# A change to a kernel

A Trainium2 kernel in raw Bass. Each change is traced through the code before it is run; then its result is given, and at the end why.

## The inputs

From the reference program:

~~~python
kernel_name = 'mk_conv_preact_d1_conv_nhwc1024_a5e183'
_drawn_inputs = setup_inputs
def setup_inputs(seed: int = 0):
    np.random.seed(seed)
    _w = jnp.asarray
    def _rec_inputs():
        import jax
        import jax.numpy as jnp
        _gk = jax.random.key(seed)
        x = -0.0002928 + 1 * jax.random.normal(jax.random.fold_in(_gk, 1), (2, 16, 128, 1024), jnp.float32)
        return x
    x = _rec_inputs()
    def _L0_conv_setup():
        import jax, jax.numpy as jnp
        import numpy as np
        EMBED_DIM = 1024
        NUM_HEADS = 16
        LB_HEADS = 8
        LA_HEADS = 8
        HEAD_DIM = EMBED_DIM // NUM_HEADS
        def _masked_attention(xf, Wq, Wk, Wv, lookahead):
            q = jnp.einsum('bnd,hed->bhne', xf, Wq)
            k = jnp.einsum('bnd,hed->bhne', xf, Wk)
            v = jnp.einsum('bnd,hed->bhne', xf, Wv)
            scale = 1.0 / jnp.sqrt(jnp.asarray(q.shape[-1], q.dtype))
            s = jnp.einsum('bhqe,bhke->bhqk', q, k) * scale
            n = s.shape[-1]
            i = jnp.arange(n)
            mask = i[:, None] <= i[None, :] if lookahead else i[:, None] >= i[None, :]
            s = jnp.where(mask, s, jnp.finfo(s.dtype).min)
            p = jax.nn.softmax(s, axis=-1)
            return jnp.einsum('bhqk,bhke->bhqe', p, v)
        key = jax.random.key(seed)
        ks = jax.random.split(key, 8)
        B, T, F, D = (2, 16, 128, EMBED_DIM)
        def xavier(k, shape):
            fan_out, fan_in = (shape[-2], shape[-1])
            lim = float(np.sqrt(6.0 / (fan_in + fan_out)))
            return jax.random.uniform(k, shape, jnp.float32, -lim, lim)
        return {'x': jax.random.normal(ks[0], (B, T, F, D), jnp.float32), 'Wq_lb': xavier(ks[1], (LB_HEADS, HEAD_DIM, D)), 'Wk_lb': xavier(ks[2], (LB_HEADS, HEAD_DIM, D)), 'Wv_lb': xavier(ks[3], (LB_HEADS, HEAD_DIM, D)), 'Wq_la': xavier(ks[4], (LA_HEADS, HEAD_DIM, D)), 'Wk_la': xavier(ks[5], (LA_HEADS, HEAD_DIM, D)), 'Wv_la': xavier(ks[6], (LA_HEADS, HEAD_DIM, D)), 'Wo': xavier(ks[7], (D, D))}
    _L0_conv_all = _L0_conv_setup()
    _L0_conv_in = {k: v for k, v in _L0_conv_all.items() if k in ('Wq_lb', 'Wk_lb', 'Wv_lb', 'Wq_la', 'Wk_la', 'Wv_la', 'Wo', )}
    del _L0_conv_all
    return {
        "x": x,
        "L0_conv_Wq_lb": _L0_conv_in["Wq_lb"],
        "L0_conv_Wk_lb": _L0_conv_in["Wk_lb"],
        "L0_conv_Wv_lb": _L0_conv_in["Wv_lb"],
        "L0_conv_Wq_la": _L0_conv_in["Wq_la"],
        "L0_conv_Wk_la": _L0_conv_in["Wk_la"],
        "L0_conv_Wv_la": _L0_conv_in["Wv_la"],
        "L0_conv_Wo": _L0_conv_in["Wo"],
    }
def setup_inputs(seed=0):
    import zlib
    import numpy as np
    out = dict(_drawn_inputs(seed))
    spreads = {}
    factors = {}
    for name, (base, spread) in spreads.items():
        noise = np.random.default_rng([zlib.crc32(name.encode()), seed]).standard_normal(out[name].shape)
        drawn = base * np.exp(spread * noise) if base else spread * noise
        out[name] = jnp.asarray(drawn.astype(out[name].dtype))
    for name, factor in factors.items():
        out[name] = (out[name] * factor).astype(out[name].dtype)
    return out
~~~

## The kernel

This version passes the check below. Parts that the changes do not touch are left out, as marked.

~~~python
from contextlib import ExitStack
import concourse.bass as bass
from concourse import mybir
F32 = mybir.dt.float32
F32R = mybir.dt.float32r
BF16 = mybir.dt.bfloat16
ALU = mybir.AluOpType
ACT = mybir.ActivationFunctionType
AX = mybir.AxisListType
P = 128
B = 2
T = 2048
D = 1024
E = 64
HEADS = 8
KINDS = 2
LB, LA = 0, 1
G_HEADS = KINDS * B * HEADS
NC = D // P
NQ = 512
GROUP = 32
GN_EPS = 1e-5
SCALE = float(E) ** -0.5
MASKED = -1.0e30
def reached(eng, sem, value):
    if isinstance(value, int) and value <= 0:
        return
    eng.wait_ge(sem, value)
BLOCKS = 16
PAIR_BLOCKS = 8
V_RAWS = 4
TOK = T // P
V_TILES = PAIR_BLOCKS * (T // NQ)
TILES_KIND = V_TILES + TOK
HALF = T // 2
X_UNITS = 2 * NC
X_SLOTS = 4
X_PLACES = 12
FIRST_ORDER = (0, 1, 4, 5, 2, 3, 6, 7)
def project(nc, xT, wqk, wv, qk_h, qk_l, v_h, v_l):
    with ExitStack() as ctx:
        def sb(name, shape, dt=F32):
            return ctx.enter_context(nc.sbuf_tensor(name, shape, dt))
        def sem(name):
            return ctx.enter_context(nc.semaphore(name))
# ... lines 46 to 57 left out
        square = sb("square", [P, NC])
# ... lines 59 to 64 left out
        with nc.sbuf_tensor("x_first", [P, X_PLACES - X_SLOTS, HALF], F32) as x_first:
# ... lines 66 to 68 left out
        bank = [ctx.enter_context(nc.psum_tensor(f"proj{n}", [P, NQ], F32)) for n in range(8)]
# ... lines 70 to 96 left out
        def blocks(eng, final, body):
            turns = PAIR_BLOCKS // 2 - final
            with eng.Fori(1, turns) as m:
                for u in range(2):
                    body(2 * m + u, u, True)
            if final:
                for u in range(2):
                    body(2 * turns + u, u, False)
        def tile(b, kind, t):
            return (b * KINDS + kind) * TILES_KIND + t
        def raw(b, kind, n):
            return 2 + (b * KINDS + kind) * PAIR_BLOCKS + n
        def unit(b, h):
            return (h // 2, h % 2) if b == 0 else (h % NC, h // NC)
        def columns(half):
            return slice(half * HALF, (half + 1) * HALF)
        def place(b, h):
            return h % X_PLACES if b == 0 else h % X_SLOTS
        def staged(n):
            return xs[:, n, :] if n < X_SLOTS else x_first[:, n - X_SLOTS, :]
        def loads(b, again, h):
            if b == 0:
                return h // X_PLACES + 1
            return 2 + (again * X_UNITS + h) // X_SLOTS + 1
        def wait_x_low(eng, b, h):
            if b == 0:
                eng.wait_ge(x_low_pool, h + 1)
            elif h % 2 == 0:
                eng.wait_ge(x_low_pool, X_UNITS + h // 2 + 1)
            else:
                eng.wait_ge(x_low_dve, h // 2 + 1)
        block = ctx.enter_context(nc.Block())
        @block.sync
        def _(sp):
            def load_w(src, r):
                reached(sp, w_low, r)
                sp.dma_start(w_raw[:, :], src).then_inc(w_loaded, 16)
            def load_x(b, again, h):
                if b == 0 and h >= X_PLACES:
                    wait_x_low(sp, 0, h - X_PLACES)
                elif b == 1 and h < X_SLOTS:
                    sp.wait_ge(v_low, again * V_RAWS + h + 1)
                elif b == 1 and again:
                    wait_x_low(sp, 1, h - X_SLOTS)
                elif b == 1:
                    sp.wait_ge(x_counted, X_UNITS + h - X_SLOTS + 1)
                c, half = unit(b, h)
                sp.dma_start(staged(place(b, h)), xT[b, c][:, columns(half)]).then_inc(x_loaded[place(b, h)], 16)
            def load_v(b, kind):
                for k in range(V_RAWS):
                    if (b, kind) == (0, LA):
                        sp.wait_ge(x_counted, 2 * X_UNITS - X_SLOTS + k + 1)
                    elif kind == LA:
                        sp.wait_ge(v_low, 2 * V_RAWS + k + 1)
                    else:
                        wait_x_low(sp, b, X_UNITS - X_SLOTS + k)
                    sp.dma_start(xs[:, k, :], wv[kind, k]).then_inc(v_loaded[k], 16)
            def store(high, low, t, n):
                slot = t % 2
                for dst, stage, done, stored in ((high, stage_h, out_high, stored_h), (low, stage_l, out_low, stored_l)):
                    sp.wait_ge(done, n + 1)
                    sp.dma_start(dst, stage[:, slot, :].bitcast(F32)).then_inc(stored[slot], 16)
            def load_later(b, kind, n):
                later = (n + (kind * PAIR_BLOCKS + 2)) % BLOCKS
                load_w(wqk[bass.ds(later, 1)].rearrange("a p d -> (a p) d"), n + raw(b, kind, 0))
            def store_qk(b, kind, n, q, position):
                row = n // 4 * (B * 4) + n % 4 + (kind * 2 * B + b) * 4
                store(*(kept[bass.ds(row, 1), :, q * NQ:(q + 1) * NQ].rearrange("a p t -> (a p) t")
                        for kept in (qk_h, qk_l)), q, position)
# ... lines 166 to 171 left out
                    def one(n, u, more, b=b, kind=kind):
                        if more:
                            load_later(b, kind, n)
                        for q in range(T // NQ):
                            store_qk(b, kind, n, q, n * 4 + tile(b, kind, q))
# ... lines 177 to 205 left out
            for s in (*stored_h, *stored_l):
                sp.wait_ge(s, 16 * (B * KINDS * TILES_KIND // 2))
        def low_x(eng, b, h, done):
            c, half = unit(b, h)
            eng.wait_ge(x_high, b * X_UNITS + h + 1)
            eng.tensor_tensor(xl[:, c, columns(half)], staged(place(b, h)), xh[:, c, columns(half)].bitcast(F32),
                              ALU.subtract).then_inc(done, 1)
        @block.gpsimd
        def _(pool):
            for h in range(X_UNITS):
                low_x(pool, 0, h, x_low_pool)
            for h in range(0, X_UNITS, 2):
                low_x(pool, 1, h, x_low_pool)
        @block.tensor
        def _(pe):
            products = ((wh, xh), (wh, xl), (wl, xh))
            def product(t, c, of):
                u, q = t // 4, t % 4
                for w, x in of:
                    last = nc.tensor.matmul(bank[t][:, :], w[:, u, c, :], x[:, c, q * NQ:(q + 1) * NQ],
                                            start=(c == 0 and w is wh and x is xh), stop=(c == NC - 1 and w is wl))
                return last
            def sum_mean(k, chunks):
                pe.wait_ge(channel_ready, k + 1)
                reached(pe, var_ready, k)
                nc.tensor.matmul(bank[7][:, chunks], average[:, :], channel[:, chunks, 0],
                                 start=True, stop=True).then_inc(mean_summed, 1)
            def sum_var(k, chunks):
                pe.wait_ge(spread_ready, k + 1)
                nc.tensor.matmul(bank[7][:, NC + chunks.start:NC + chunks.stop], average[:, :], spread[:, chunks],
                                 start=True, stop=True).then_inc(var_summed, 1)
# ... lines 237 to 256 left out
            def first_blocks_again():
                pe.wait_ge(w_low, raw(1, LB, 0))
                for at, t in enumerate(FIRST_ORDER):
                    pe.wait_ge(out_low, tile(1, LB, 0) - 8 + t + 1)
                    for c in range(NC):
                        if at % 4 == 0:
                            wait_x_low(pe, 1, at // 4 * NC + c)
                        last = product(t, c, products)
                    last.then_inc(tile_done, 1)
            pe.wait_ge(average_ready, 5)
            for b in range(B):
                for kind in range(KINDS):
# ... lines 269 to 288 left out
                    for t in range(TOK):
# ... lines 290 to 304 left out
                        last.then_inc(tile_done, 1)
        def split_block(eng, high, u, r, freed):
            reached(eng, tile_done, freed)
            if high:
                eng.wait_ge(w_loaded, r * 16 + 16)
                eng.activation(wh[:, u, :, :], w_raw[:, :].rearrange("p (c e) -> p c e", c=NC),
                               ACT.Copy).then_inc(w_high, 1)
            else:
                eng.wait_ge(w_high, r + 1)
                eng.tensor_tensor(wl[:, u, :, :], w_raw[:, :].rearrange("p (c e) -> p c e", c=NC),
                                  wh[:, u, :, :].bitcast(F32), ALU.subtract).then_inc(w_low, 1)
        def split_v(eng, high, b, kind):
            reached(eng, tile_done, tile(b, kind, 0))
            for k in range(V_RAWS):
# ... lines 319 to 326 left out
                else:
                    eng.wait_ge(v_high, r * V_RAWS + k + 1)
                    eng.tensor_tensor(vl[:, cs, :], src, vh[:, cs, :].bitcast(F32),
                                      ALU.subtract).then_inc(v_low, 1)
        def high_out(eng, t, n):
            slot = t % 2
            eng.wait_ge(tile_done, n + 1)
            reached(eng, stored_h[slot], n // 2 * 16)
            reached(eng, out_low, n - 1)
            eng.activation(stage_h[:, slot, :], bank[t % 8][:, :], ACT.Copy).then_inc(out_high, 1)
        def low_out(eng, t, n):
            slot = t % 2
            eng.wait_ge(out_high, n + 1)
            reached(eng, stored_l[slot], n // 2 * 16)
            eng.tensor_tensor(stage_l[:, slot, :], bank[t % 8][:, :], stage_h[:, slot, :].bitcast(F32),
                              ALU.subtract).then_inc(out_low, 1)
        def weights_and_tiles(eng, high, b, between):
            part_out = high_out if high else low_out
            for kind in range(KINDS):
                def one(n, u, more, b=b, kind=kind):
                    for q in range(T // NQ):
                        part_out(eng, 4 * u + q, n * 4 + tile(b, kind, q))
                    if more:
                        split_block(eng, high, u, n + raw(b, kind, 0), n * 4 + tile(b, kind, 4))
# ... lines 351 to 366 left out
        AGAIN = {8: (0, 1), 9: (2, 3), 11: (4, 5), 12: (6, 7)}
        @block.scalar
        def _(act):
            def high_x(b, h):
                c, half = unit(b, h)
                if b == 0 and half == 0:
                    act.wait_ge(x_normal, c + 1)
                elif b == 0:
                    act.wait_ge(x_normal_act, c + 1)
                else:
                    act.wait_ge(x_normal, NC + h + 1)
                    act.wait_ge(tile_done, tile(0, LA, V_TILES + (half + 1) * TOK // 2))
                nc.scalar.activation(xh[:, c, columns(half)], staged(place(b, h)), ACT.Copy).then_inc(x_high, 1)
            def root(k, chunks):
                act.wait_ge(var_ready, k + 1)
                nc.scalar.activation(deviation[:, chunks], group_var[:, chunks],
                                     ACT.Sqrt).then_inc(deviation_ready, 1)
            def between_first(kind, at, t):
                if kind == LA and at == "before" and t == 5:
                    root(NC, slice(0, NC))
                if kind == LA and at == "before" and t in AGAIN:
                    for h in AGAIN[t]:
                        high_x(1, h)
            def between_second(kind, at, t):
                if at == "first" and t < 2:
                    for h in range(X_UNITS - 8 + 4 * t, X_UNITS - 4 + 4 * t):
                        high_x(1, h)
            for u in range(2):
                split_block(act, True, u, u, 0)
            for c in range(NC):
                root(c, slice(c, c + 1))
                act.wait_ge(offset_ready, c + 1)
                n = place(0, 2 * c + 1)
                nc.scalar.activation(staged(n), staged(n), ACT.Identity, bias=offset[:, c:c + 1],
# ... lines 401 to 406 left out
        def _(dve):
            def count_x(b, h):
                c, half = unit(b, h)
                n = place(b, h)
                dve.wait_ge(x_loaded[n], 16 * loads(b, False, h))
                for q in range(2):
                    last = nc.vector.bn_stats(stats[:, c, 2 * half + q, :], staged(n)[:, q * NQ:(q + 1) * NQ])
                last.then_inc(x_counted, 1)
            def gather(k, chunks, counted):
                dve.wait_ge(x_counted, counted)
                for c in range(chunks.start, chunks.stop):
                    last = nc.vector.bn_aggr(channel[:, c, :], stats[:, c, :, :])
                last.then_inc(channel_ready, 1)
            def centred(k, chunks):
                dve.wait_ge(mean_summed, k + 1)
                nc.vector.tensor_copy(group_mean[:, chunks], bank[7][:, chunks]).then_inc(dve_step, 1)
                dve.wait_ge(dve_step, 4 * k + 1)
                nc.vector.tensor_tensor(centre[:, chunks], channel[:, chunks, 0], group_mean[:, chunks],
                                        ALU.subtract).then_inc(dve_step, 1)
                dve.wait_ge(dve_step, 4 * k + 2)
                nc.vector.tensor_tensor(square[:, chunks], centre[:, chunks], centre[:, chunks],
                                        ALU.mult).then_inc(dve_step, 1)
                dve.wait_ge(dve_step, 4 * k + 3)
                nc.vector.tensor_tensor(spread[:, chunks], square[:, chunks], channel[:, chunks, 1],
                                        ALU.add).then_inc(spread_ready, 1)
            def variance(k, chunks):
                dve.wait_ge(var_summed, k + 1)
                nc.vector.tensor_scalar(group_var[:, chunks], bank[7][:, NC + chunks.start:NC + chunks.stop], GN_EPS,
                                        None, ALU.add).then_inc(var_ready, 1)
            def inverted(k, chunks):
                dve.wait_ge(deviation_ready, k + 1)
                nc.vector.reciprocal(inverse[:, chunks], deviation[:, chunks]).then_inc(dve_step, 1)
                dve.wait_ge(dve_step, 4 * k + 4)
            def normal_x(b, h):
                c, _ = unit(b, h)
                n = place(b, h)
                dve.wait_ge(x_loaded[n], 16 * loads(b, True, h))
                nc.vector.tensor_scalar(staged(n), staged(n), group_mean[:, c:c + 1], inverse[:, c:c + 1],
                                        ALU.subtract, ALU.mult).then_inc(x_normal, 1)
            def between_first(kind, at, t):
                if kind == LB and at == "before":
# ... lines 448 to 465 left out
            def between_second(kind, at, t):
                if at == "first" and t < 2:
                    for h in range(X_UNITS - 8 + 4 * t, X_UNITS - 4 + 4 * t):
                        if t:
                            normal_x(1, h)
                        if h % 2:
                            low_x(dve, 1, h, x_low_dve)
            nc.vector.memset(average[:, :], 0.0).then_inc(average_ready, 1)
            dve.wait_ge(average_ready, 1)
            for k in range(P // GROUP):
                part = slice(k * GROUP, (k + 1) * GROUP)
                nc.vector.memset(average[part, part], 1.0 / GROUP).then_inc(average_ready, 1)
            for h in range(2):
                count_x(0, h)
# ... lines 480 to 482 left out
            for c in range(NC):
# ... lines 484 to 486 left out
                    count_x(0, 2 * c + 2)
                variance(c, chunk)
                if c + 1 < NC:
                    count_x(0, 2 * c + 3)
                inverted(c, chunk)
                nc.vector.tensor_scalar(offset[:, chunk], group_mean[:, chunk], inverse[:, chunk], -1.0,
                                        ALU.mult, ALU.mult).then_inc(offset_ready, 1)
                normal_x(0, 2 * c)
                if c + 1 < NC:
                    gather(c + 1, slice(c + 1, c + 2), 2 * c + 4)
            weights_and_tiles(dve, False, 0, between_first)
            weights_and_tiles(dve, False, 1, between_second)
STAGES = T // NQ
S_TILES = 40
M_UNITS = 40
AHEAD = 3
M_AHEAD = 23
PAIRS = G_HEADS // 2
RR = T // 16
JP = 8
OP_PIECES = 24
DIAGONAL_SLOT = {2: 4, 3: 17, 0: 22, 1: 30}
SHIFT_SLOT = {2: 6, 3: 19, 0: 24, 1: 32}
LEAVE_SLOT = {3: 0, 0: 7, 1: 12, 2: 24}
DIVIDE_SLOT = {3: 1, 0: 9, 1: 14, 2: 26}
ROUND_SLOT = {("high", 0): 4, ("high", 1): 5, ("low", 0): 6, ("low", 1): 7}
OP_SLOT = {n: (9, 23)[n // 12] + n % 12 for n in range(OP_PIECES)}
ADD_SLOT = {0: 21, 1: 35}
LOAD_TILE = (2, 5, 8, 11, 15)
LOW_DVE = (3,)
LOW_POOL = (0, 1, 2)
WO_UNITS = 16
WO_SLOT = {w: 12 + 3 * w // 2 for w in range(WO_UNITS)}
HIGH_DVE = ()
def score_tile(kind, t):
    s = 0
    while t >= 4 * (s + 1):
        t -= 4 * (s + 1)
        s += 1
    over = t - 4 * s
    qb, j = (s, t) if kind == LB else (STAGES - 1 - s, TOK - 1 - t)
    if over < 0:
        return s, t, qb, j, 0, NQ, None
    if kind == LB:
        return s, t, qb, j, over * P, NQ - over * P, over * P
    return s, t, qb, j, 0, NQ - over * P, NQ - (over + 1) * P
# ... lines 533 to 545 left out
def slots(has_next, has_before):
    plan = []
    for t in range(S_TILES):
        for step, n in (("max", t + M_AHEAD), ("scores", t + AHEAD)):
            if has_next or n < 40:
                plan.append((step, n >= 40, n % 40))
        for step, at_slot in (("diagonal", DIAGONAL_SLOT), ("shift", SHIFT_SLOT)):
# ... lines 553 to 559 left out
        for s, at in LEAVE_SLOT.items():
            if at == t and (has_before or s < 3):
                plan.append(("leave", False, s))
        for (part, half), at in ROUND_SLOT.items():
            if at == t and has_before:
                plan.append(("round " + part, False, half))
        for n, at in OP_SLOT.items():
            if at == t and has_before:
# ... lines 568 to 576 left out
def prologue():
    return ([("max", False, n) for n in range(4)] + [("diagonal", False, 0), ("shift", False, 0)]
            + [("max", False, n) for n in range(4, 12)] + [("diagonal", False, 1),
               ("shift", False, 1)]
            + [("max", False, n) for n in range(12, M_AHEAD)]
            + [("scores", False, t) for t in range(AHEAD)])
def attend(nc, x_res, wo, qk_h, qk_l, v_h, v_l, out):
    with ExitStack() as ctx:
        def sb(name, shape, dt=F32):
            return ctx.enter_context(nc.sbuf_tensor(name, shape, dt))
        def sem(name):
            return ctx.enter_context(nc.semaphore(name))
        q1 = sb("q1", [P, 2, T], F32R)
        q2 = sb("q2", [P, 2, T], F32R)
        k1 = sb("k1", [P, 2, T], F32R)
        k2 = sb("k2", [P, 2, T], F32R)
        VC = 3 * E + 1
        v = sb("v", [P, 2, TOK, VC], F32R)
        probs = sb("probs", [P, 4, NQ])
        p_high = sb("p_high", [P, 4, NQ], F32R)
        p_low = sb("p_low", [P, 4, NQ], F32R)
        acc_s = sb("acc_s", [P, NQ])
        inv_c = sb("inv_c", [E, NQ // 32])
        inv = sb("inv", [E, NQ])
        o_full = sb("o_full", [P, JP, RR])
        o_high = sb("o_high", [P, JP, RR], F32R)
        o_low = sb("o_low", [P, JP, RR], F32R)
        wo_h = sb("wo_h", [P, JP, D], F32R)
        wo_l = sb("wo_l", [P, JP, D], F32R)
        res = sb("res", [P, 2, NQ])
        part_max = sb("part_max", [P, 2, 4, 4])
        minus_max = sb("minus_max", [P, 2, 4], F32R)
        eye = sb("eye", [P, P], F32R)
        diagonal = sb("diagonal", [P, 4, P], F32R)
        below = sb("below", [P, P], F32R)
        beyond = sb("beyond", [P, P], F32R)
        def bank(name):
            return ctx.enter_context(nc.psum_tensor(name, [P, NQ], F32))
        scores = [bank(f"scores{n}") for n in range(2)]
        turning = [bank(f"turning{n}") for n in range(3)]
        acc = [bank(f"acc{n}") for n in range(2)]
        rows_bank = bank("rows")
        first_loaded = [sem(f"first_loaded{p}") for p in range(2)]
        second_loaded = [sem(f"second_loaded{p}") for p in range(2)]
        v_loaded = [sem(f"v_loaded{p}") for p in range(2)]
        wo_loaded = [sem(f"wo_loaded{n}") for n in range(2)]
        wo_high = sem("wo_high")
        wo_split = sem("wo_split")
        res_loaded = [sem(f"res_loaded{n}") for n in range(2)]
        cleared = sem("cleared")
        eye_made = sem("eye_made")
        consts = sem("consts")
        max_scored = sem("max_scored")
        max_masked = sem("max_masked")
        max_read = sem("max_read")
# ... lines 632 to 636 left out
        score_masked = sem("score_masked")
        exp_done = sem("exp_done")
        high_act = sem("high_act")
        high_dve = sem("high_dve")
        low_pool = sem("low_pool")
        low_dve = sem("low_dve")
        weighed = sem("weighed")
        acc_copied = sem("acc_copied")
        divide_step = sem("divide_step")
# ... lines 646 to 651 left out
        def pairs(eng, body):
            for i in range(PAIRS):
                after = i + 1 - (i + 1 == PAIRS)
                body(i, LB if i < PAIRS // 2 else LA,
                     None if i + 1 == PAIRS else LB if after < PAIRS // 2 else LA)
        def heads(eng, do):
            for step, _, n in prologue():
                do(step, LB, 0, 0, n)
            def pair(i, kind, then):
                for p in range(2):
                    of = kind if p == 0 else then
                    following = (i, 1) if p == 0 else (i + 1, 0)
                    has_before = p == 1 or not isinstance(i, int) or i > 0
                    for step, later, n in slots(of is not None, has_before):
                        if later:
                            do(step, of, *following, n)
                        else:
                            do(step, kind, i, p, n)
            pairs(eng, pair)
            for step in ("leave", "invert", "spread", "divide"):
                do(step, LA, PAIRS, 0, 3)
            for part, half in ROUND_SLOT:
                do("round " + part, None, PAIRS, 0, half)
            for half in range(2):
                for n in range(12 * half, 12 * half + 12):
                    do("project", None, PAIRS, 0, n)
                do("add", None, PAIRS, 0, half)
        places = {}
        def take_place(step, kind, i, p, n):
            if step in ("max", "shift"):
                places[step, 2 * i + p, n] = len(places)
        heads(None, take_place)
        taken_by = list(places)
        def turn_bank(step, i, p, n):
            return turning[places[step, 2 * i + p, n] % 3]
        def wait_turn(eng, step, i, p, n):
            place = places[step, 2 * i + p, n]
            if place >= 3:
                before, head, unit = taken_by[place - 3]
                if before == "max":
                    eng.wait_ge(max_read, head * M_UNITS + unit + 1)
                else:
                    eng.wait_ge(shift_ready, head * STAGES + unit + 1)
        def count(i, p, per_head, n):
            return i * (2 * per_head) + (p * per_head + n)
        def taken(members, n):
            return n // 4 * len(members) + sum(m <= n % 4 for m in members)
        HIGH_ACT = tuple(m for m in range(4) if m not in HIGH_DVE)
        def wait_one(eng, sem, members, i, p, n):
            reached(eng, sem, count(i, p, S_TILES // 4 * len(members), taken(members, n)))
        def wait_high(eng, i, p, n):
            if n % 4 in HIGH_DVE:
                wait_one(eng, high_dve, HIGH_DVE, i, p, n)
            else:
                wait_one(eng, high_act, HIGH_ACT, i, p, n)
        def wait_low(eng, i, p, n):
            if n % 4 in LOW_DVE:
                wait_one(eng, low_dve, LOW_DVE, i, p, n)
            else:
                wait_one(eng, low_pool, LOW_POOL, i, p, n)
        def low_part(eng, done, kind, i, p, n):
            part = slice(0, score_tile(kind, n % S_TILES)[5])
            wait_high(eng, i, p, n)
            reached(eng, weighed, count(i, p, S_TILES, n - 3))
            eng.tensor_tensor(p_low[:, n % 4, part], probs[:, n % 4, part],
                              p_high[:, n % 4, part].bitcast(F32), ALU.subtract).then_inc(done, 1)
        def first_head(i, p):
            return isinstance(i, int) and (i, p) == (0, 0)
        def put_diagonal(eng, i, p, n):
            eng.wait_ge(max_ready, count(i, p, STAGES, n + 1))
            reached(eng, row_ready, count(i, p, STAGES, n))
            eng.tensor_tensor(diagonal[:, :, :],
                              eye[:, :].bitcast(F32).rearrange("p (a q) -> p a q", a=1).broadcast_to([P, 4, P]),
                              minus_max[:, n % 2, :].rearrange("p (r a) -> p r a", a=1)
                              .bitcast(F32).broadcast_to([P, 4, P]), ALU.mult).then_inc(diagonal_made, 1)
        block = ctx.enter_context(nc.Block())
        @block.sync
        def _(sp):
            def load_head(i, p, kind, during=None):
                row = i + kind * PAIRS // 2
                def at(tile):
                    if during is not None:
                        sp.wait_ge(weighed, count(*during, S_TILES, tile))
                for dst, loaded, kept, key, tile in (
                        (q1[0:E], first_loaded, qk_h, False, LOAD_TILE[0]), (k1[0:E], first_loaded, qk_h, True, None),
# ... lines 737 to 741 left out
                    sp.dma_start(dst[:, p, :].bitcast(F32), src).then_inc(loaded[p], 16)
                for cols, kept, tile in ((slice(0, E), v_h, LOAD_TILE[3]), (slice(2 * E, 3 * E), v_l, LOAD_TILE[4])):
                    at(tile)
                    sp.dma_start(v[:, p, :, cols].bitcast(F32),
                                 kept[bass.ds(2 * i + p, 1)].rearrange("a p t e -> (a p) t e")).then_inc(v_loaded[p], 16)
            def residual(g, half):
                reached(sp, stored[half], g * 16)
                sp.dma_start(res[:, half, :], x_res[bass.ds(g, 1)].rearrange("a p d -> (a p) d")
                             [:, half * NQ:(half + 1) * NQ]).then_inc(res_loaded[half], 16)
            def rows_out(g, half):
                sp.wait_ge(added, g * 2 + (half + 1))
                sp.dma_start(out[bass.ds(g, 1)].rearrange("a p d -> (a p) d")[:, half * NQ:(half + 1) * NQ],
                             res[:, half, :]).then_inc(stored[half], 16)
# ... lines 755 to 780 left out
        def _(pool):
            nc.gpsimd.memset(probs[:, 0, 0 * P:1 * P], 0.0).then_inc(eye_made, 1)
            nc.gpsimd.memset(probs[:, 0, 1 * P:2 * P], 0.0).then_inc(eye_made, 1)
            nc.gpsimd.memset(probs[:, 0, 2 * P:3 * P], 0.0).then_inc(eye_made, 1)
            pool.wait_ge(eye_made, 3)
            nc.gpsimd.affine_select(out=probs[:, 0, 0 * P:1 * P], in_=probs[:, 0, 0 * P:1 * P], compare_op=ALU.not_equal, fill=1.0,
                                    base=0, pattern=[[-1, P]], channel_multiplier=1).then_inc(eye_made, 1)
            nc.gpsimd.affine_select(out=probs[:, 0, 1 * P:2 * P], in_=probs[:, 0, 1 * P:2 * P], compare_op=ALU.is_ge, fill=MASKED,
                                    base=0, pattern=[[1, P]], channel_multiplier=-1).then_inc(consts, 1)
            nc.gpsimd.affine_select(out=probs[:, 0, 2 * P:3 * P], in_=probs[:, 0, 2 * P:3 * P], compare_op=ALU.is_ge, fill=MASKED,
                                    base=0, pattern=[[-1, P]], channel_multiplier=1).then_inc(consts, 1)
            pool.wait_ge(consts, 2)
# ... lines 793 to 802 left out
            def do(step, kind, i, p, n):
                if step == "scores" and n % 4 in LOW_POOL:
                    low_part(pool, low_pool, kind, i, p, n)
            heads(pool, do)
        @block.scalar
        def _(act):
            def do(step, kind, i, p, n):
                if step == "shift":
                    act.wait_ge(row_ready, count(i, p, STAGES, n + 1))
                    qb = n if kind == LB else STAGES - 1 - n
                    nc.scalar.activation(q2[E:E + 1, p, qb * NQ:(qb + 1) * NQ],
                                         turn_bank("shift", i, p, n)[E:E + 1, :],
                                         ACT.Copy).then_inc(shift_ready, 1)
                elif step == "scores":
                    s, at, _, _, _, cols, square = score_tile(kind, n)
                    if square is None:
                        act.wait_ge(scored, count(i, p, S_TILES, n + 1))
                    else:
                        act.wait_ge(score_masked, count(i, p, 4 * STAGES, at + 1))
                    wait_low(act, i, p, n - 4)
                    nc.scalar.activation(probs[:, n % 4, 0:cols], scores[n % 2][:, 0:cols], ACT.Exp,
                                         scale=SCALE).then_inc(exp_done, 1)
                    if n % 4 in HIGH_ACT:
                        reached(act, weighed, count(i, p, S_TILES, n - 3))
                        nc.scalar.activation(p_high[:, n % 4, 0:cols], scores[n % 2][:, 0:cols], ACT.Exp,
                                             scale=SCALE).then_inc(high_act, 1)
                elif step == "leave":
                    tiles = -1 if n == 3 else 2 * (n + 1) * (n + 2) - 1
                    act.wait_ge(weighed, count(i, p, S_TILES, tiles + 1))
                    reached(act, o_ready, count(i, p, STAGES, -1 if n == 3 else n))
                    nc.scalar.activation(acc_s[:, :].rearrange("p (a j r) -> p a j r", a=2, j=JP),
                                         acc[n % 2][:, :].rearrange("p (r j a) -> p a j r", j=JP, a=2),
                                         ACT.Copy).then_inc(acc_copied, 1)
                elif step == "weights":
                    act.wait_ge(wo_loaded[n % 2], 16 * (n // 2 + 1))
                    nc.scalar.activation(wo_h[:, n // 2, (n % 2) * NQ:(n % 2 + 1) * NQ], res[:, n % 2, :],
                                         ACT.Copy).then_inc(wo_high, 1)
                elif step == "round high":
                    act.wait_ge(o_ready, count(i, p, STAGES, 0))
                    reached(act, projected, count(i, p, 2, -2))
                    js = slice(n * JP // 2, (n + 1) * JP // 2)
                    nc.scalar.activation(o_high[:, js, :], o_full[:, js, :], ACT.Copy).then_inc(o_high_ready, 1)
            heads(act, do)
        @block.vector
        def _(dve):
            dve.wait_ge(eye_made, 4)
            dve.wait_ge(consts, 2)
            for n, made in enumerate((eye, below, beyond)):
                nc.vector.tensor_copy(made[:, :], probs[:, 0, n * P:(n + 1) * P]).then_inc(consts, 1)
            dve.wait_ge(consts, 5)
            def divided(i, p, n):
                return count(i, p, 3 * STAGES, 3 * n) if n < 3 else count(i, p, 3 * STAGES, -3)
            def div_kind(kind, i, p, n):
                if n == 3 and p == 0 and isinstance(i, int) and i == PAIRS // 2:
                    return LB
                return kind
            def both_parts(kind, i, p, n):
                if n % 4 in HIGH_DVE:
                    cols = score_tile(kind, n % S_TILES)[5]
                    dve.wait_ge(exp_done, count(i, p, S_TILES, n + 1))
                    reached(dve, weighed, count(i, p, S_TILES, n - 3))
                    nc.vector.tensor_copy(p_high[:, n % 4, 0:cols],
                                          probs[:, n % 4, 0:cols]).then_inc(high_dve, 1)
                if n % 4 in LOW_DVE:
                    low_part(dve, low_dve, kind, i, p, n)
            def do(step, kind, i, p, n):
                if step == "diagonal":
                    put_diagonal(dve, i, p, n)
                elif step == "max":
                    s, r, m, _, key, cols, square = max_unit(kind, n)
                    bank_of = turn_bank("max", i, p, n)
                    dve.wait_ge(max_scored, count(i, p, M_UNITS, n + 1))
                    if square is not None:
                        own = bank_of[:, square - key:square - key + P]
                        nc.vector.tensor_tensor(own, own, (beyond if kind == LB else below)[:, :].bitcast(F32),
                                                ALU.add).then_inc(max_masked, 1)
                        dve.wait_ge(max_masked, count(i, p, 4 * STAGES, 4 * s + r + 1))
                    at = r if kind == LB else 3 - r
                    nc.vector.tensor_reduce(part_max[:, s % 2, at, m:m + 1], bank_of[:, 0:cols],
                                            AX.X, ALU.max).then_inc(max_read, 1)
                    if r == 3 and m == s:
                        dve.wait_ge(max_read, count(i, p, M_UNITS, n + 1))
                        nc.vector.tensor_reduce(minus_max[:, s % 2, :], part_max[:, s % 2, :, 0:s + 1],
                                                AX.X, ALU.max, negate=True).then_inc(max_ready, 1)
                elif step == "scores":
                    s, at, _, _, col, _, square = score_tile(kind, n)
                    if square is not None:
                        dve.wait_ge(scored, count(i, p, S_TILES, n + 1))
                        own = scores[n % 2][:, square - col:square - col + P]
                        nc.vector.tensor_tensor(own, own, (below if kind == LB else beyond)[:, :].bitcast(F32),
                                                ALU.add).then_inc(score_masked, 1)
                    if n or p or not isinstance(i, int) or i:
                        both_parts(kind, i, p, n - 1)
                elif step == "values" and n == S_TILES - 1 - AHEAD:
                    if isinstance(i, int) and (i, p) == (PAIRS - 1, 1):
                        both_parts(kind, i, p, S_TILES - 1)
                elif step == "weights":
                    part = (slice(None), n // 2, slice((n % 2) * NQ, (n % 2 + 1) * NQ))
                    dve.wait_ge(wo_high, n + 1)
                    nc.vector.tensor_tensor(wo_l[part], res[:, n % 2, :], wo_h[part].bitcast(F32),
                                            ALU.subtract).then_inc(wo_split, 1)
                elif step == "invert":
                    done = count(i, p, STAGES, n + 1) if n < 3 else count(i, p, STAGES, 0)
                    steps = divided(i, p, n)
                    dve.wait_ge(acc_copied, done)
                    nc.vector.transpose(inv[:, :], acc_s[E:P, :]).then_inc(divide_step, 1)
                    dve.wait_ge(divide_step, steps + 1)
                    nc.vector.reciprocal(inv_c[:, :], inv[:, :].rearrange("e (b c) -> e b c", c=32)[:, :, 0]
                                         ).then_inc(divide_step, 1)
                elif step == "spread":
                    steps = divided(i, p, n)
                    dve.wait_ge(divide_step, steps + 2)
                    nc.vector.transpose(inv[:, :], inv_c[:, :].rearrange("e (b c) -> e b c", c=1)
                                        .broadcast_to([E, NQ // 32, 32])).then_inc(divide_step, 1)
                elif step == "divide":
                    dve.wait_ge(divide_step, divided(i, p, n) + 3)
                    if n == 0:
                        reached(dve, o_low_ready, count(i, p, 2, 0))
                    qb = n if div_kind(kind, i, p, n) == LB else STAGES - 1 - n
                    rows = slice(qb * NQ // 16, (qb + 1) * NQ // 16)
# ... lines 923 to 927 left out
                elif step == "round low":
                    dve.wait_ge(o_high_ready, count(i, p, 2, n - 1))
                    js = slice(n * JP // 2, (n + 1) * JP // 2)
                    nc.vector.tensor_tensor(o_low[:, js, :], o_full[:, js, :], o_high[:, js, :].bitcast(F32),
                                            ALU.subtract).then_inc(o_low_ready, 1)
                elif step == "add":
                    half = n
                    dve.wait_ge(projected, count(i, p, 2, half - 1))
                    dve.wait_ge(res_loaded[half], 16 * count(i, p, 1, 0))
                    nc.vector.tensor_tensor(res[:, half, :], rows_bank[:, :], res[:, half, :],
                                            ALU.add).then_inc(added, 1)
            heads(dve, do)
        @block.tensor
        def _(pe):
            pe.wait_ge(consts, 5)
            def do(step, kind, i, p, n):
                if step == "max":
                    _, _, _, qc, key, cols, _ = max_unit(kind, n)
                    if n == 0:
                        pe.wait_ge(first_loaded[p], 64 * (i + 1))
                    wait_turn(pe, "max", i, p, n)
                    to = turn_bank("max", i, p, n)
                    nc.tensor.matmul(to[:, 0:cols], q1[:, p, qc * P:(qc + 1) * P],
                                     k1[:, p, key:key + cols], start=True, stop=True).then_inc(max_scored, 1)
                elif step == "shift":
                    if first_head(i, p) and n == 0:
                        pe.wait_ge(cleared, 10)
                    pe.wait_ge(diagonal_made, count(i, p, STAGES, n + 1))
                    wait_turn(pe, "shift", i, p, n)
                    nc.tensor.matmul(turn_bank("shift", i, p, n)[:, :], v[:, 0, 0, E:E + 1].broadcast_to([P, P]), diagonal[:, :, :],
                                     start=True, stop=True).then_inc(row_ready, 1)
                elif step == "scores":
                    s, at, qb, j, col, cols, _ = score_tile(kind, n)
                    if n == 0:
                        pe.wait_ge(second_loaded[p], 32 * (i + 1))
                    if at == 0:
                        pe.wait_ge(shift_ready, count(i, p, STAGES, s + 1))
                    if (n - 2) % 4 in HIGH_ACT:
                        wait_one(pe, high_act, HIGH_ACT, i, p, n - 2)
                    else:
                        reached(pe, exp_done, count(i, p, S_TILES, n - 1))
                    keys = slice(j * P, (j + 1) * P)
                    queries = slice(qb * NQ + col, qb * NQ + col + cols)
                    to = scores[n % 2]
                    nc.tensor.matmul(to[:, 0:cols], k1[:, p, keys], q1[:, p, queries], start=True, stop=False)
                    nc.tensor.matmul(to[:, 0:cols], k2[:, p, keys], q2[:, p, queries],
                                     start=False, stop=True).then_inc(scored, 1)
                elif step == "values":
                    s, at, _, j, col, cols, _ = score_tile(kind, n)
                    first, final = at == 0, at == 4 * (s + 1) - 1
                    if n == 0:
                        pe.wait_ge(v_loaded[p], 32 * (i + 1))
                    if first:
                        reached(pe, acc_copied, count(i, p, STAGES, s - 1))
                    wait_low(pe, i, p, n)
                    high, low = p_high[:, n % 4, 0:cols], p_low[:, n % 4, 0:cols]
                    sums = acc[s % 2]
                    nc.tensor.matmul(sums[:, col:col + cols], v[:, p, j, 0:P], high, start=first, stop=False,
                                     skip_group_check=True)
                    nc.tensor.matmul(sums[0:E + 1, col:col + cols], v[:, p, j, P:VC], high, start=False,
                                     stop=False, skip_group_check=True)
                    nc.tensor.matmul(sums[:, col:col + cols], v[:, p, j, 0:P], low, start=False, stop=final,
                                     skip_group_check=True).then_inc(weighed, 1)
                elif step == "project":
                    half, piece = n // 12, n % 12
                    if n == 0:
                        pe.wait_ge(o_low_ready, count(i, p, 2, 0))
                    if piece == 0:
                        reached(pe, added, count(i, p, 2, half - 2))
                    cols = slice(half * NQ, (half + 1) * NQ)
                    products = [(j, o, w) for j in range(JP)
                                for o, w in ((o_high, wo_h), (o_high, wo_l), (o_low, wo_h))]
                    for k in range(piece * 2, piece * 2 + 2):
                        j, o, w = products[k]
                        last = nc.tensor.matmul(rows_bank[:, :], o[:, j, :], w[:, j, cols],
                                                start=(k == 0), stop=(k == 23))
                    if piece == 11:
                        last.then_inc(projected, 1)
            heads(pe, do)
def build(nc, xT, x_res, wqk, wv, wo, qk_h, qk_l, v_h, v_l, out):
    project(nc, xT, wqk, wv, qk_h, qk_l, v_h, v_l)
    attend(nc, x_res, wo, qk_h, qk_l, v_h, v_l, out)
def kernel(**inputs):
# ... lines 1011 to 1013 left out
    def f32(a):
        return np.asarray(a)
# ... lines 1016 to 1030 left out
    ins = {k: nc.dram_tensor(k, a.shape, F32, kind="ExternalInput").ap() for k, a in arrays.items()}
    qk_h, qk_l = (nc.dram_tensor(name, (G_HEADS, P, T), F32, kind="Internal").ap() for name in ("qk_h", "qk_l"))
    v_h, v_l = (nc.dram_tensor(name, (G_HEADS, P, TOK, E), F32, kind="Internal").ap() for name in ("v_h", "v_l"))
    out = nc.dram_tensor("out", (G_HEADS, P, D), F32, kind="ExternalOutput").ap()
# ... lines 1035 to 1039 left out
~~~

## The check

Each version is built for the chip and then run in the instruction-level simulator with its race detector on. The run must end, and the outputs must be finite and agree with the reference within bounds. A version can fail by a data race, a semaphore race, a deadlock, NaN or inf, wrong values, a read of memory that it has not written, or a refusal by the build. The simulator fills memory that was never written with NaN and refuses most reads of bytes that still belong to an earlier tile. The race detector takes semaphore waits and drains, with what follows from them, as order. Queue order serves between TensorE's matmuls and transposes, except in the row-tile case below; on another engine it does not order a compute instruction's write after an earlier compute instruction's read, whatever the distance. It also counts as data races, when nothing orders them, two engines on one PSUM bank and 32-partition quadrant, reads included; two matmuls from different row tiles of one tiling mode into one bank and quadrant; and two Pool instructions in which different Q7 cores both read or both write the same 16 partitions, the cores being counted from each operand's start partition. A wait on an engine's compute instruction covers its earlier compute instructions. Most reads of SBUF or PSUM bytes last written under another tensor's name are refused, padding included.

## Change 1, to the kernel above

~~~diff
--- before.py
+++ after.py
@@ -499,14 +499,17 @@
 STAGES = T // NQ
 S_TILES = 40
 M_UNITS = 40
-AHEAD = 3
+AHEAD = 4
+P_PLACES = 5
+SCORE_BANKS = 3
+TURN_BANKS = 2
 M_AHEAD = 23
 PAIRS = G_HEADS // 2
 RR = T // 16
 JP = 8
 OP_PIECES = 24
 DIAGONAL_SLOT = {2: 4, 3: 17, 0: 22, 1: 30}
-SHIFT_SLOT = {2: 6, 3: 19, 0: 24, 1: 32}
+SHIFT_SLOT = {2: 8, 3: 19, 0: 24, 1: 32}
 LEAVE_SLOT = {3: 0, 0: 7, 1: 12, 2: 24}
 DIVIDE_SLOT = {3: 1, 0: 9, 1: 14, 2: 26}
 ROUND_SLOT = {("high", 0): 4, ("high", 1): 5, ("low", 0): 6, ("low", 1): 7}
@@ -592,9 +595,9 @@
         k2 = sb("k2", [P, 2, T], F32R)
         VC = 3 * E + 1
         v = sb("v", [P, 2, TOK, VC], F32R)
-        probs = sb("probs", [P, 4, NQ])
-        p_high = sb("p_high", [P, 4, NQ], F32R)
-        p_low = sb("p_low", [P, 4, NQ], F32R)
+        probs = sb("probs", [P, P_PLACES, NQ])
+        p_high = sb("p_high", [P, P_PLACES, NQ], F32R)
+        p_low = sb("p_low", [P, P_PLACES, NQ], F32R)
         acc_s = sb("acc_s", [P, NQ])
         inv_c = sb("inv_c", [E, NQ // 32])
         inv = sb("inv", [E, NQ])
@@ -612,8 +615,8 @@
         beyond = sb("beyond", [P, P], F32R)
         def bank(name):
             return ctx.enter_context(nc.psum_tensor(name, [P, NQ], F32))
-        scores = [bank(f"scores{n}") for n in range(2)]
-        turning = [bank(f"turning{n}") for n in range(3)]
+        scores = [bank(f"scores{n}") for n in range(SCORE_BANKS)]
+        turning = [bank(f"turning{n}") for n in range(TURN_BANKS)]
         acc = [bank(f"acc{n}") for n in range(2)]
         rows_bank = bank("rows")
         first_loaded = [sem(f"first_loaded{p}") for p in range(2)]
@@ -683,17 +686,19 @@
         heads(None, take_place)
         taken_by = list(places)
         def turn_bank(step, i, p, n):
-            return turning[places[step, 2 * i + p, n] % 3]
+            return turning[places[step, 2 * i + p, n] % TURN_BANKS]
         def wait_turn(eng, step, i, p, n):
             place = places[step, 2 * i + p, n]
-            if place >= 3:
-                before, head, unit = taken_by[place - 3]
+            if place >= TURN_BANKS:
+                before, head, unit = taken_by[place - TURN_BANKS]
                 if before == "max":
                     eng.wait_ge(max_read, head * M_UNITS + unit + 1)
                 else:
                     eng.wait_ge(shift_ready, head * STAGES + unit + 1)
         def count(i, p, per_head, n):
             return i * (2 * per_head) + (p * per_head + n)
+        def score_bank(i, p, n):
+            return scores[count(i, p, S_TILES, n) % SCORE_BANKS]
         def taken(members, n):
             return n // 4 * len(members) + sum(m <= n % 4 for m in members)
         HIGH_ACT = tuple(m for m in range(4) if m not in HIGH_DVE)
@@ -712,9 +717,9 @@
         def low_part(eng, done, kind, i, p, n):
             part = slice(0, score_tile(kind, n % S_TILES)[5])
             wait_high(eng, i, p, n)
-            reached(eng, weighed, count(i, p, S_TILES, n - 3))
-            eng.tensor_tensor(p_low[:, n % 4, part], probs[:, n % 4, part],
-                              p_high[:, n % 4, part].bitcast(F32), ALU.subtract).then_inc(done, 1)
+            reached(eng, weighed, count(i, p, S_TILES, n - P_PLACES + 1))
+            eng.tensor_tensor(p_low[:, n % P_PLACES, part], probs[:, n % P_PLACES, part],
+                              p_high[:, n % P_PLACES, part].bitcast(F32), ALU.subtract).then_inc(done, 1)
         def first_head(i, p):
             return isinstance(i, int) and (i, p) == (0, 0)
         def put_diagonal(eng, i, p, n):
@@ -819,12 +824,12 @@
                         act.wait_ge(scored, count(i, p, S_TILES, n + 1))
                     else:
                         act.wait_ge(score_masked, count(i, p, 4 * STAGES, at + 1))
-                    wait_low(act, i, p, n - 4)
-                    nc.scalar.activation(probs[:, n % 4, 0:cols], scores[n % 2][:, 0:cols], ACT.Exp,
+                    wait_low(act, i, p, n - P_PLACES)
+                    nc.scalar.activation(probs[:, n % P_PLACES, 0:cols], score_bank(i, p, n)[:, 0:cols], ACT.Exp,
                                          scale=SCALE).then_inc(exp_done, 1)
                     if n % 4 in HIGH_ACT:
-                        reached(act, weighed, count(i, p, S_TILES, n - 3))
-                        nc.scalar.activation(p_high[:, n % 4, 0:cols], scores[n % 2][:, 0:cols], ACT.Exp,
+                        reached(act, weighed, count(i, p, S_TILES, n - P_PLACES + 1))
+                        nc.scalar.activation(p_high[:, n % P_PLACES, 0:cols], score_bank(i, p, n)[:, 0:cols], ACT.Exp,
                                              scale=SCALE).then_inc(high_act, 1)
                 elif step == "leave":
                     tiles = -1 if n == 3 else 2 * (n + 1) * (n + 2) - 1
@@ -860,9 +865,9 @@
                 if n % 4 in HIGH_DVE:
                     cols = score_tile(kind, n % S_TILES)[5]
                     dve.wait_ge(exp_done, count(i, p, S_TILES, n + 1))
-                    reached(dve, weighed, count(i, p, S_TILES, n - 3))
-                    nc.vector.tensor_copy(p_high[:, n % 4, 0:cols],
-                                          probs[:, n % 4, 0:cols]).then_inc(high_dve, 1)
+                    reached(dve, weighed, count(i, p, S_TILES, n - P_PLACES + 1))
+                    nc.vector.tensor_copy(p_high[:, n % P_PLACES, 0:cols],
+                                          probs[:, n % P_PLACES, 0:cols]).then_inc(high_dve, 1)
                 if n % 4 in LOW_DVE:
                     low_part(dve, low_dve, kind, i, p, n)
             def do(step, kind, i, p, n):
@@ -888,7 +893,7 @@
                     s, at, _, _, col, _, square = score_tile(kind, n)
                     if square is not None:
                         dve.wait_ge(scored, count(i, p, S_TILES, n + 1))
-                        own = scores[n % 2][:, square - col:square - col + P]
+                        own = score_bank(i, p, n)[:, square - col:square - col + P]
                         nc.vector.tensor_tensor(own, own, (below if kind == LB else beyond)[:, :].bitcast(F32),
                                                 ALU.add).then_inc(score_masked, 1)
                     if n or p or not isinstance(i, int) or i:
@@ -962,13 +967,10 @@
                         pe.wait_ge(second_loaded[p], 32 * (i + 1))
                     if at == 0:
                         pe.wait_ge(shift_ready, count(i, p, STAGES, s + 1))
-                    if (n - 2) % 4 in HIGH_ACT:
-                        wait_one(pe, high_act, HIGH_ACT, i, p, n - 2)
-                    else:
-                        reached(pe, exp_done, count(i, p, S_TILES, n - 1))
+                    wait_high(pe, i, p, n - SCORE_BANKS)
                     keys = slice(j * P, (j + 1) * P)
                     queries = slice(qb * NQ + col, qb * NQ + col + cols)
-                    to = scores[n % 2]
+                    to = score_bank(i, p, n)
                     nc.tensor.matmul(to[:, 0:cols], k1[:, p, keys], q1[:, p, queries], start=True, stop=False)
                     nc.tensor.matmul(to[:, 0:cols], k2[:, p, keys], q2[:, p, queries],
                                      start=False, stop=True).then_inc(scored, 1)
@@ -980,7 +982,7 @@
                     if first:
                         reached(pe, acc_copied, count(i, p, STAGES, s - 1))
                     wait_low(pe, i, p, n)
-                    high, low = p_high[:, n % 4, 0:cols], p_low[:, n % 4, 0:cols]
+                    high, low = p_high[:, n % P_PLACES, 0:cols], p_low[:, n % P_PLACES, 0:cols]
                     sums = acc[s % 2]
                     nc.tensor.matmul(sums[:, col:col + cols], v[:, p, j, 0:P], high, start=first, stop=False,
                                      skip_group_check=True)
~~~

### Trace

1. The diff, hunk by hunk.
 - Constants: `AHEAD` 3→4; new `P_PLACES = 5`, `SCORE_BANKS = 3`, `TURN_BANKS = 2`; `SHIFT_SLOT[2]` 6→8.
 - `probs`, `p_high`, `p_low`: four places become five.
 - `scores`: 2 PSUM banks become 3. `turning`: 3 become 2.
 - `turn_bank`/`wait_turn`: modulus and distance 3→2. New `score_bank` uses a running tile count modulo 3.
 - `low_part`: index `n % 5`, `weighed` wait at n-4.
 - ACT scores: `wait_low` at n-5, `weighed` at n-4, new indices.
 - `both_parts`: the same change in the `HIGH_DVE` branch. DVE mask: `score_bank`.
 - PE scores: the wait becomes `wait_high(pe, i, p, n - SCORE_BANKS)`, and the bank becomes `score_bank`.
 - PE values: index `n % 5`.

2. Space. PSUM needs 3 + 2 + 2 + 1 = 8 banks of 2 KiB; the Trainium skill's PSUM page gives 8 per partition, so it fits. SBUF bytes per partition:
 - q1, q2, k1, k2: 4 × 16384 = 65536.
 - v: 2·16·193·4 = 24704.
 - probs, p_high, p_low: 3 × 10240 = 30720.
 - acc_s 2048, inv_c 64, inv 2048.
 - o_full, o_high, o_low: 12288.
 - wo_h, wo_l: 65536.
 - res 4096, part_max 128, minus_max 32.
 - eye 512, diagonal 2048, below 512, beyond 512.
 The sum is 210784. The SBUF page gives roughly 208 KiB usable, so about 2,000 bytes remain. `project` leaves its `ExitStack` before `attend` starts. It fits, though tightly.

3. Can the five-place ring be overwritten too early? Tile n reuses the place of tile n-5.
 - `probs`: ACT calls `wait_low(act, i, p, n - P_PLACES)`, so the subtract that read tile n-5 is done.
 - `p_high`: `reached(act, weighed, count(i, p, S_TILES, n - P_PLACES + 1))` asks for n-4 finished tiles, which includes tile n-5. The subtract's read is covered by the same `wait_low`.
 - `p_low`: the same `weighed` value.
 First trips: at n = 4 in head 0, `weighed` is asked for 0 and skipped, and place 4 is fresh. At n = 5 it is 1 and place 0 returns. At n = 39 it is 35 and place 4 returns. Since 40 % 5 = 0, the ring continues across heads. For tile -1, -1 % 5 = 4 is the place of tile 39, and `n % S_TILES` gives 39 with 128 columns in both kinds. `probs` place 0 also held the constants, but PE waits for `consts` 5 first. Closed.

4. Three score banks. `score_bank` uses 80i + 40p + n modulo 3. Head 1 begins at 40 % 3 = 1, directly after tile 39 in bank 0, so the rotation is unbroken. PE waits `wait_high(n - 3)`: the second Exp of tile n-3 has read that bank, after its first Exp on the same engine and after any mask that ACT waited for. For n = 0 in head 1, tile -3 has residue 1; `taken` gives -4 + 2 = -2 and the wait is 40 - 2 = 38, which is tile 37 of head 0. `HIGH_ACT` holds all four residues, so the count agrees. Closed.

5. Two turning banks. Place 2 waits for place 0, and so on, on `max_read` or `shift_ready`. For a max unit, DVE increments `max_read` as it reads the bank, and its mask comes before that. For a shift, ACT's copy increments `shift_ready`. In the prologue, max 0..3 are followed by diagonal 0 and shift 0; shift 0 takes place 4 and waits for place 2. DVE consumes units in the same order, so no cycle appears there. Closed for overwrite.

6. Does the final low part still come after its scores? The DVE line `elif step == "values" and n == S_TILES - 1 - AHEAD` now fires at values 35. Scores 39 is generated at slot 35 and its step handles tile 38. Where `values` is appended lies in omitted lines of `slots`, but tile 39's high part does not depend on values 35 coming later, since its `weighed` wait is for tile 34. Nothing fails here on the printed lines.

7. Is every shift row made before its first scores tile? PE says `if at == 0: pe.wait_ge(shift_ready, count(i, p, STAGES, s + 1))`. From `score_tile`, stages start at tiles 0, 4, 12 and 24. `slots` issues scores n at slot n - 4:
 - Stage 2: tile 12 at slot 8.
 - Stage 3: tile 24 at slot 20; its shift is at slot 19, earlier.
 - Next head's stage 0: tile 40 at slot 36; shift at 24.
 - Next head's stage 1: tile 44 at slot 0 of the next head; shift at 32 before it.
 Only stage 2 is in question: `SHIFT_SLOT` has `2: 8`, the very slot of scores 12. Before the change it was shift at 6 against scores at slot 9.

8. Order inside slot 8. `slots` first runs `for step, n in (("max", t + M_AHEAD), ("scores", t + AHEAD))` and appends both. Only then comes `for step, at_slot in (("diagonal", DIAGONAL_SLOT), ("shift", SHIFT_SLOT))`. The body of the latter loop is partly left out, but it is written after the scores append, and every printed placement in this plan is a `plan.append`. The plan for t = 8 is thus max 31, scores 12, then shift 2.

9. Follow this on head 0. The prologue performs shifts 0 and 1, so `shift_ready` reaches 2. On PE at slot 8, scores 12 has s = 2 and at = 0, and waits for `shift_ready >= 3`. The third increment is ACT's copy in its "shift" step, which waits `row_ready` at count 3. That increment is on PE's matmul in PE's own shift 2, which PE's program places behind the blocked scores 12. PE waits on ACT and ACT on PE. ACT is held even earlier, as its own plan has scores 12 before shift 2 and that waits for `scored` 13.

10. Can anything else raise `shift_ready` to 3? The only printed `then_inc(shift_ready, 1)` is ACT's copy, one per shift. Shift 3 is at slot 19. Semaphore waits on PE's stream are in program order, and the reordering the Trainium skill describes is only a pull-ahead of weight loads, not a matmul passing a blocked one. The cycle remains.

11. Weighing. The rings, the bank rotation and the space close; steps 3 and 4 show the freeing waits for the buffers. The forecast is that PE stops at scores 12 of the first head, at every schedule, before any output row is written. The sole reservation is the omitted body of the diagonal/shift loop, which would have to put the shift ahead of scores already appended. A deadlock is expected first.

Verdict before the run: it deadlocks (chance of passing: 4 in 100).

### Result

The version deadlocked.

~~~text
DeadlockException: Deadlock detected!
simulate(): machine quiescent with 15 timeline(s) still parked — deadlock:
  Core 0: ACT waits for PE, PE waits for ACT.
  The program has branches, so an instruction said to be still to come may never run.
  Core 0: ACT is stuck at I-10662 (EventSemaphore, just before kernel.py:828): scored (Sem165) is 12 and must be >= 13. PE I-25750 (Matmult, kernel.py:975) would add
~~~

## Trying a fix

Step 9 found it: the message's `scored` at 12, needing 13, is ACT held at head 0's scores 12 while PE waits for `shift_ready` 3. `2: 8` in `SHIFT_SLOT` caused it. Shift 2 needs a slot after diagonal 4 and before 8; slot 7 delays it most.

~~~diff
--- before.py
+++ after.py
@@ -510,5 +510,5 @@
 OP_PIECES = 24
 DIAGONAL_SLOT = {2: 4, 3: 17, 0: 22, 1: 30}
-SHIFT_SLOT = {2: 8, 3: 19, 0: 24, 1: 32}
+SHIFT_SLOT = {2: 7, 3: 19, 0: 24, 1: 32}
 LEAVE_SLOT = {3: 0, 0: 7, 1: 12, 2: 24}
 DIVIDE_SLOT = {3: 1, 0: 9, 1: 14, 2: 26}
~~~

Shift 2 now follows scores 11 and precedes scores 12 on PE and ACT, so `shift_ready` can reach 3. The other shifts already precede their stages. With two turning banks, shift 2 waits for max 29, max 31 for max 30, and max 32 for the shift's copy, with no cycle. Space is unchanged. The left-out lines of `slots` and a race or refusal hidden by the early stop remain the risk; a pass is likely. Chance of passing: 88 in 100.

The patched version passed the check.

The pass confirms that shift 2 in slot 7 ends the deadlock in the simulator; the patched version was not run on a chip. The patch cures the fault and gives up one slot of the shift's intended delay. "Shift 2 needs a slot after diagonal 4" is too strict: `slots` handles diagonals before shifts, so slot 4 itself would likely keep that order. No run tested the ring and bank hunks alone.

## Why change 1 failed

The deciding rule comes from the code: an engine that runs its steps in order must not wait in one step for a result that needs a later step of its own, and within one slot the order of emission decides. Before the change, `AHEAD = 3` put scores 12 at slot 9 and the shift at 6. `AHEAD = 4` and `2: 8` together brought both into slot 8, where scores 12 comes first.

A chip would hang too: the Trainium skill's page on debugging hangs lists unsatisfiable semaphore waits as a cause.

The trace in hindsight. The forecast was right. Step 8 decided it, by placing scores 12 ahead of shift 2 within slot 8, and step 9 turned that into the cycle.

Step 8 rested on the left-out body of the diagonal and shift loop. The deadlock, and the pass of the patched version with only that slot changed to 7, settle that doubt for this case. The pass also agrees, in the simulator, with the five places, three score banks and two turning banks of steps 3 to 5, and with step 6, though it tested none of them alone.

To carry over. When a change issues a consumer earlier or its producer later in a slotted plan shared by several engines, recompute both positions, including the append order inside a shared slot. Then check that no engine waits in one step for a result that needs a later step of that same engine, directly or through another engine.
